# A change to a kernel

A Trainium2 kernel in raw Bass. Each change is traced through the code before it is run; then its result is given, and at the end why.

## The inputs

The reference program's inputs, by name, type and shape:

~~~text
L0_attn_x: float32 [2, 2048, 128]
L0_attn_Wq: float32 [8, 128, 128]
L0_attn_bq: float32 [8, 128]
L0_attn_Wk: float32 [8, 128, 128]
L0_attn_bk: float32 [8, 128]
L0_attn_Wv: float32 [8, 128, 128]
L0_attn_bv: float32 [8, 128]
L0_attn_Wo: float32 [8, 128, 128]
L0_attn_bo: float32 [8, 128]
L0_attn_ln1_s: float32 [8, 128]
L0_attn_ln1_b: float32 [8, 128]
L0_attn_Wf1: float32 [8, 128, 512]
L0_attn_bf1: float32 [8, 512]
L0_attn_Wf2: float32 [8, 512, 128]
L0_attn_bf2: float32 [8, 128]
L0_attn_ln2_s: float32 [8, 128]
L0_attn_ln2_b: float32 [8, 128]
L0_ffn_Wr: float32 [128, 8]
L0_ffn_W1: float32 [8, 128, 512]
L0_ffn_b1: float32 [8, 512]
L0_ffn_W2: float32 [8, 512, 128]
L0_ffn_b2: float32 [8, 128]
~~~

## The kernel

This version passes the check below. Parts that the changes do not touch are left out, as marked.

~~~python
import concourse.bass as bass
from concourse import mybir
from contextlib import ExitStack
L, D, F, E = 8, 128, 512, 8
T, P = 4096, 128
SEQ_TILES = 4
TS = 512
TILES = T // TS
STEPS = L * TILES
TT = T // P
MT = TT + E - 1
MTP = MT + 1
FC = F // P
EPS_LN, EPS_IN, EPS_Z = 1e-6, 1e-5, 1e-6
CQ, CK, CV, CF1 = 0, D, 2 * D, 3 * D
SCOLS = 3 * D + F
CO, CF2, CP = 0, D, D + F
BQ, BK, BV, BO, S1C, B1C, BF2, S2C, B2C, BF1 = range(10)
WCOLS = CP + 9 + FC
PAIRS = MTP // 2
MCOLS = 2 * F + FC
def build(nc, x, spack, wpack, wr, mpack, b2, out):
    f32, f32r, bf16, i32, u32 = mybir.dt.float32, mybir.dt.float32r, mybir.dt.bfloat16, mybir.dt.int32, mybir.dt.uint32
    ALU, ACT, AX = mybir.AluOpType, mybir.ActivationFunctionType, mybir.AxisListType
    ctx = ExitStack()
    with ctx:
        def sb(name, shape, dt=f32):
            return ctx.enter_context(nc.sbuf_tensor(name, shape, dt))
        def sem(name):
            return ctx.enter_context(nc.semaphore(name))
        xs = nc.dram_tensor("moe_in", (MTP * P, D), f32, kind="Internal").ap()
        ys = nc.dram_tensor("moe_out", (MTP * P, D), f32, kind="Internal").ap()
        x0 = sb("x0", [P, TT, D])
        xT = sb("xT", [P, T])
        w = sb("w", [P, 2, WCOLS])
        wst = sb("wst", [P, SCOLS])
        wh = sb("wh", [P, 2, SCOLS], f32r)
        wl = sb("wl", [P, 2, SCOLS], f32r)
        xh = sb("xh", [P, TS], f32r)
        xl = sb("xl", [P, TS], f32r)
        x1h = sb("x1h", [P, TS], f32r)
        x1l = sb("x1l", [P, TS], f32r)
        ident = sb("ident", [P, P])
        qz = sb("qz", [P, TILES, TS])
        mq = sb("mq", [P, 4, TS])
        kvz = sb("kvz", [P, 8, TS])
        kz, vz = kvz[:, 0:4, :], kvz[:, 4:8, :]
        xg = kvz[:, :, :].rearrange("p (t a) (b d) -> p (t a b) d", a=1, d=D)
        mk = sb("mk", [P, 4, TS])
# ... lines 50 to 53 left out
        ybuf = sb("ybuf", [P, 2, TS])
        nbuf = sb("nbuf", [P, 2, TS])
        x1 = sb("x1", [P, 2, TS])
        st = sb("st", [P, 2, 4, 6])
        ag = sb("ag", [P, 2, 4, 2])
# ... lines 59 to 62 left out
        kvp = sb("kvp", [P, TILES])
        ks = sb("ks", [P, 2, 6])
        nwo = sb("nwo", [P, 2, D])
        bo2 = sb("bo2", [P, 2])
# ... lines 67 to 94 left out
        ones_r = sb("ones_r", [1, P])
        wm = sb("wm", [P, 2, MCOLS])
        b2r = sb("b2r", [1, 2, D])
        mx = sb("mx", [P, 2, D])
        mxT = sb("mxT", [P, 2, D])
        mh = sb("mh", [P, 2, FC, P])
        my = sb("my", [P, 2, D])
        res = qz[:, 0:4, :].rearrange("p g (a d) -> p g a d", d=D)
        zero = nbuf[:, 0, :]
        B = [ctx.enter_context(nc.psum_tensor(f"bank{i}", [P, TS], f32)) for i in range(8)]
        QKV, OB, O2, TOK, FEAT, HB = B[0:2], B[2], B[3], B[4], B[5], B[6:8]
        in_x, in_w, in_r = [sem(f"in_x{i}") for i in range(4)], [sem(f"in_w{i}") for i in range(2)], sem("in_r")
        in_s, wh_d, wl_d, xh_d, xl_d, x1h_d, x1l_d = (sem(n) for n in ("in_s", "wh_d", "wl_d", "xh_d", "xl_d", "x1h_d", "x1l_d"))
        consts = sem("consts")
        st0_d, ag0_d, ve0_d, rs0_d, xn_d = sem("st0_d"), sem("ag0_d"), sem("ve0_d"), sem("rs0_d"), sem("xn_d")
        xn_T, xT_d, logits_d, rchain, rexp = sem("xn_T"), sem("xT_d"), sem("logits_d"), sem("rchain"), sem("rexp")
        rdiff, onehot_d, counts_d, slots_d, expid_d = sem("rdiff"), sem("onehot_d"), sem("counts_d"), sem("slots_d"), sem("expid_d")
        zeroed, scattered, gathered = sem("zeroed"), sem("scattered"), sem("gathered")
        m_w = [sem(f"m_w{i}") for i in range(2)]
        m_T, m_xT, m_f1, m_h, m_f2, m_y, m_st = sem("m_T"), sem("m_xT"), sem("m_f1"), sem("m_h"), sem("m_f2"), sem("m_y"), sem("m_st")
        qkv_mm, qkv_ev, min_d, exp_d = sem("qkv_mm"), sem("qkv_ev"), sem("min_d"), sem("exp_d")
        K_d, KV_d, Q_d, cchain, coef_d, nwo_d, bo_mm, bo_d = (sem(n) for n in
            ("K_d", "KV_d", "Q_d", "cchain", "coef_d", "nwo_d", "bo_mm", "bo_d"))
        ln_d, s_d, eq_d = sem("ln_d"), sem("s_d"), sem("eq_d")
        o_mm, o_gelu, h_mm, h_gelu, f2_mm, f2_gelu = (sem(n) for n in ("o_mm", "o_gelu", "h_mm", "h_gelu", "f2_mm", "f2_gelu"))
        y_d, tok_d, bn_d, ag_d, ve_d, rs_d, nrm_d, feat_d, xo_d = ([sem(f"{n}{i}") for i in (1, 2)] for n in
            ("y_d", "tok_d", "bn_d", "ag_d", "ve_d", "rs_d", "nrm_d", "feat_d", "xo_d"))
        fin_T, fin_r1, fin_r2, fin_st = sem("fin_T"), sem("fin_r1"), sem("fin_r2"), [sem(f"fin_st{i}") for i in range(4)]
        block = ctx.enter_context(nc.Block())
        LOOP = range(2, 50)
        def steps(eng, step, first=-6):
            for j in range(first, LOOP.start):
                step(j, lambda k: 0)
            with eng.Fori(0, len(LOOP) // 16, 1) as turn:
                scaled = {k: eng.snap(turn * int(16 * k)) for k in (0.125, 0.25, 5 / 16, 1, 1.25, 2, 3, 4, 5, 15)}
                n = scaled.get
                for j in range(LOOP.start, LOOP.start + 16):
                    step(j, n)
            for j in range(LOOP.stop, STEPS + 2):
                step(j, lambda k: 0)
        def ok(i):
            return 0 <= i < STEPS
        def pair(j):
            if j == 0:
                return 0
            if j < LOOP.stop:
                k = (j - LOOP.start) % 16
                return 1 + 5 * ((j - LOOP.start) // 16) + (0, 2, 6, 8, 12).index(k) if j > 0 and k in (0, 2, 6, 8, 12) else None
            p = 1 + 5 * (len(LOOP) // 16) + (j - LOOP.stop) // 2
            return p if j % 2 == 0 and p < PAIRS else None
        def tile_of(i):
            return slice(i % TILES * TS, (i % TILES + 1) * TS)
        def lay(i):
            return i // TILES % 2
        def vec(i, c):
            return w[:, lay(i), CP + c:CP + c + 1]
        def seq(i):
            return i // SEQ_TILES % 2
        def nseq(i, n):
            return n(0.25) + i // SEQ_TILES + 1
        @block.sync
        def _(eng):
            for c in range(4):
                eng.dma_start(x0[:, 8 * c:8 * c + 8, :],
                              x[c * 1024:(c + 1) * 1024, :].rearrange("(a p) d -> p a d", p=P)).then_inc(in_x[c], 16)
            eng.dma_start(wrs[:, :], wr).then_inc(in_r, 16)
            eng.dma_start(wst[:, :], spack[0, :, :]).then_inc(in_s, 16)
            for m in range(2):
                eng.dma_start(w[:, m, :], wpack[m, :, :]).then_inc(in_w[m], 16)
            eng.wait_ge(consts, 1)
            xz = xs.rearrange("(p a) d -> p (a d)", p=P)
            for c in range(MTP * D // TS):
                eng.dma_start(xz[:, c * TS:(c + 1) * TS], zero).then_inc(zeroed, 16)
            def split_weights(m):
                eng.wait_ge(wl_d, m)
                eng.dma_start(wst[:, :], spack[bass.ds(m, 1), :, :].rearrange("l p c -> p (l c)")).then_inc(in_s, 16)
            def load_experts(row):
                for i in range(2):
                    ex = eng.value_load(exi[0:1, bass.ds(row + i, 1)], min_val=0, max_val=E - 1)
                    eng.dma_start(wm[:, i, :], mpack[bass.ds(ex, 1), :, :].rearrange("e p c -> p (e c)")).then_inc(m_w[i], 16)
                    eng.dma_start(b2r[0:1, i, :], b2[bass.ds(ex, 1), :]).then_inc(m_w[i], 16)
                    eng.dma_start(mx[:, i, :], xs[bass.ds((row + i) * P, P), :]).then_inc(m_w[i], 16)
            def step(j, n):
                if j == -1:
                    eng.wait_ge(expid_d, 1)
                    eng.wait_ge(scattered, 16 * TT)
                    load_experts(0)
                if j % TILES == TILES - 1 and 0 < (j + 9) // TILES < L:
                    split_weights(n(0.125) + (j + 9) // TILES)
                if (j + 7) % TILES == 0 and (j + 7) // TILES < L:
                    m = (j + 7) // TILES
                    if m >= 2:
                        eng.wait_ge(xo_d[1], n(1) + j - 1)
                        eng.dma_start(w[:, m % 2, :], wpack[bass.ds(n(0.125) + m, 1), :, :].rearrange("l p c -> p (l c)")).then_inc(in_w[m % 2], 16)
                p = pair(j)
                if p is not None:
                    eng.wait_ge(m_f2, n(5 / 16) + p + 1)
                    if p + 1 < PAIRS:
                        load_experts(n(5 / 16) * 2 + 2 * (p + 1))
                    eng.wait_ge(m_y, n(5 / 16) + p + 1)
                    eng.dma_start(ys[bass.ds((n(5 / 16) + p) * (2 * P), 2 * P), :].rearrange("(i p) d -> p i d", i=2), my[:, :, :]).then_inc(m_st, 16)
            steps(eng, step, first=-7)
            ov = out.rearrange("(g a p) d -> g p a d", p=P, a=4)
            for g in range(TILES):
                eng.wait_ge(fin_r2, 4 * (g + 1))
                eng.dma_start(ov[g], res[:, g % 4, :, :]).then_inc(fin_st[g % 4], 16)
            for g in range(4):
                eng.wait_ge(fin_st[g], 16 * TILES // 4)
        @block.gpsimd
        def _(eng):
            eng.memset(zero, 0.0).then_inc(consts, 1)
            eng.memset(ident[:, :], 0.0).then_inc(consts, 1)
            eng.memset(mhalf[:, :], -0.5).then_inc(consts, 1)
            eng.memset(epst[:, :], EPS_LN).then_inc(consts, 1)
            eng.memset(one[:, :], 1.0).then_inc(consts, 1)
            eng.memset(onesb[:, :], 1.0).then_inc(consts, 1)
            eng.memset(onest[:, :], 1.0).then_inc(consts, 1)
            eng.memset(ones_r[:, :], 1.0).then_inc(consts, 1)
            eng.iota(w8[:, :], [[-1, E]], base=E, channel_multiplier=0, allow_small_or_imprecise_dtypes=True).then_inc(consts, 1)
            eng.iota(tix[:, :], [[1, MTP]], base=0, channel_multiplier=0, allow_small_or_imprecise_dtypes=True).then_inc(consts, 1)
            eng.wait_ge(consts, 10)
            eng.affine_select(out=ident[:, :], in_=ident[:, :], compare_op=ALU.not_equal, fill=1.0,
                              base=0, pattern=[[-1, P]], channel_multiplier=1).then_inc(consts, 1)
            eng.affine_select(out=tri[:, :], in_=onesb[:, :], compare_op=ALU.is_gt, fill=0.0,
                              base=0, pattern=[[1, P]], channel_multiplier=-1).then_inc(consts, 1)
            eng.wait_ge(ag0_d, 1)
            eng.tensor_scalar(rs0[:, 0, :], ag0[:, :, 1], EPS_IN, 1.0, ALU.add, ALU.mult).then_inc(ve0_d, 1)
            eng.wait_ge(ve0_d, 1)
            eng.tensor_tensor(out=rs0[:, 1, :], in0=rs0[:, 0, :], in1=mhalf[:, :], op=ALU.pow).then_inc(rs0_d, 1)
            eng.wait_ge(slots_d, 1)
            eng.wait_ge(zeroed, 16 * (MTP * D // TS))
            for t in range(TT):
                eng.indirect_dma_start(xs, bass.IndirectOffsetOnAxis(ap=slot[:, t:t + 1], axis=0),
                                       xn[:, t, :], None).then_inc(scattered, 16)
            def norm_root(g, i, n):
                eng.wait_ge(ag_d[i], n(1) + g + 1)
                eng.tensor_tensor(out=ve[:, i, :], in0=ag[:, i, :, 1], in1=epst[:, :], op=ALU.add).then_inc(ve_d[i], 1)
                eng.wait_ge(ve_d[i], n(1) + g + 1)
                eng.tensor_tensor(out=rstd[:, i, :], in0=ve[:, i, :], in1=mhalf[:, 0:4], op=ALU.pow).then_inc(rs_d[i], 1)
            def lower(low, whole, high):
                return eng.tensor_tensor(out=low, in0=whole, in1=high.bitcast(f32), op=ALU.subtract)
            def step(j, n):
                a = j + 6
                if ok(a) and a % TILES == 0:
                    eng.wait_ge(wh_d, n(0.125) + a // TILES + 1)
                    lower(wl[:, lay(a), :], wst[:, :], wh[:, lay(a), :]).then_inc(wl_d, 1)
                if ok(j):
                    norm_root(j, 0, n)
                if ok(a):
                    eng.wait_ge(xh_d, n(1) + a + 1)
                    lower(xl[:, :], xT[:, tile_of(a)], xh[:, :]).then_inc(xl_d, 1)
                if ok(j):
                    eng.wait_ge(x1h_d, n(1) + j + 1)
                    lower(x1l[:, :], x1[:, j % 2, :], x1h[:, :]).then_inc(x1l_d, 1)
                if ok(j - 1):
                    norm_root(j - 1, 1, n)
                if j == 60:
                    eng.wait_ge(m_st, 16 * PAIRS)
                    eng.wait_ge(KV_d, STEPS)
                    for t in range(TT):
                        eng.indirect_dma_start(xg[:, t, :], None, ys,
                                               bass.IndirectOffsetOnAxis(ap=slot[:, t:t + 1], axis=0)).then_inc(gathered, 16)
            steps(eng, step)
        @block.scalar
        def _(eng):
# ... lines 260 to 264 left out
            def expert_gelus(p, n):
                nc.scalar.preload_act_table_set("gelu_and_others")
                for i in range(2):
                    eng.wait_ge(m_f1, n(5 / 16) * 2 + 2 * p + i + 1)
                    for f in range(FC):
                        last = eng.activation(mh[:, i, f, :], HB[i][:, f * P:(f + 1) * P], ACT.Gelu,
                                              bias=wm[:, i, 2 * F + f:2 * F + f + 1])
                    last.then_inc(m_h, 1)
                nc.scalar.preload_act_table_set("gelu_apprx_tanh_and_others")
            def step(j, n):
                if ok(j):
                    eng.wait_ge(o_mm, n(1) + j + 1)
                    eng.activation(OB[:, :], OB[:, :], ACT.Gelu_apprx_tanh, bias=bo2[:, seq(j):seq(j) + 1]).then_inc(o_gelu, 1)
                if ok(j - 1):
                    for f in range(FC):
                        eng.wait_ge(h_mm, n(4) + 4 * (j - 1) + f + 1)
                        eng.activation(hb[:, f, :], HB[f % 2][:, :], ACT.Gelu_apprx_tanh, bias=vec(j - 1, BF1 + f)).then_inc(h_gelu, 1)
                if ok(j - 2):
                    eng.wait_ge(feat_d[1], n(1) + j - 1)
                    eng.activation(xT[:, tile_of(j - 2)], FEAT[:, :], ACT.Identity, scale=vec(j - 2, S2C), bias=vec(j - 2, B2C)).then_inc(xo_d[1], 1)
                if j % 2:
                    window(j, n)
                if pair(j) is not None:
                    expert_gelus(pair(j), n)
                if ok(j - 1):
                    eng.wait_ge(f2_mm, n(1) + j)
                    eng.activation(O2[:, :], O2[:, :], ACT.Gelu_apprx_tanh, bias=vec(j - 1, BF2)).then_inc(f2_gelu, 1)
                if ok(j):
                    eng.wait_ge(feat_d[0], n(1) + j + 1)
                    eng.activation(x1[:, j % 2, :], FEAT[:, :], ACT.Identity, scale=vec(j, S1C), bias=vec(j, B1C)).then_inc(xo_d[0], 1)
                a = j + 6
                if ok(a):
                    if a >= 4:
                        eng.wait_ge(KV_d, n(1) + a - 3)
                        eng.wait_ge(Q_d, n(1) + a - 3)
                    for c, (dst, b) in enumerate(((kz[:, a % 4, :], BK), (qz[:, a % TILES, :], BQ), (vz[:, a % 4, :], BV))):
                        if j % 2 == 0 or c == 2:
                            eng.wait_ge(qkv_mm, n(3) + 3 * a + c + 1)
                            if c == 2:
                                eng.wait_ge(qkv_ev, n(3) + 3 * a + 2)
                            eng.activation(dst, QKV[(3 * a + c) % 2][:, :], ACT.Identity, bias=vec(a, b)).then_inc(qkv_ev, 1)
            def window(j, n):
                ap = [a for a in (j + 4, j + 5) if ok(a)]
                sp = [g for g in (j + 1, j + 2) if ok(g)]
                if ap or sp:
                    nc.scalar.preload_act_table_set("natural_log_exp_and_others")
                for a in ap:
                    eng.wait_ge(min_d, n(2) + 2 * a + 2)
                    eng.activation(mk[:, a % 4, :], mk[:, a % 4, :], ACT.Exp).then_inc(exp_d, 1)
                    eng.activation(mq[:, a % 4, :], mq[:, a % 4, :], ACT.Exp).then_inc(exp_d, 1)
                for g in sp:
                    eng.wait_ge(Q_d, n(1) + g + 1)
                    if j == -1 and g == 0:
                        eng.wait_ge(scattered, 16 * TT)
                    if g % SEQ_TILES == 0:
                        eng.wait_ge(coef_d, nseq(g, n))
                    eng.activation(sz[:, g % 4, :], qz[:, g % TILES, :], ACT.Ln, scale=ks[:, seq(g), 2:3], bias=one[:, 0:1]).then_inc(ln_d, 1)
                for g in sp:
                    eng.wait_ge(ln_d, n(1) + g + 1)
                    eng.activation(sz[:, g % 4, :], sz[:, g % 4, :], ACT.Exp, scale=-1.0).then_inc(s_d, 1)
                if ap or sp:
                    nc.scalar.preload_act_table_set("gelu_apprx_tanh_and_others")
            steps(eng, step)
        @block.vector
        def _(eng):
# ... lines 330 to 341 left out
            def link(ins):
                chain[0] += 1
                ins.then_inc(rchain, 1)
                eng.wait_ge(rchain, chain[0])
# ... lines 346 to 379 left out
                link(eng.scalar_tensor_tensor(out=exf[:, :], in0=tix[:, :], scalar=ntf[0:1, 3, e:e + 1],
                                              in1=exf[:, :], op0=ALU.is_ge, op1=ALU.add))
            eng.tensor_copy(exi[:, :], exf[:, :]).then_inc(expid_d, 1)
            def upper(high, whole):
                return eng.tensor_copy(high, whole)
            def add(g, i, n):
                if i == 0:
                    eng.wait_ge(o_gelu, n(1) + g + 1)
                    eng.tensor_tensor(out=ybuf[:, 0, :], in0=OB[:, :], in1=xT[:, tile_of(g)], op=ALU.add).then_inc(y_d[0], 1)
                else:
                    eng.wait_ge(f2_gelu, n(1) + g + 1)
                    eng.tensor_tensor(out=ybuf[:, 1, :], in0=O2[:, :], in1=x1[:, g % 2, :], op=ALU.add).then_inc(y_d[1], 1)
            def moments(g, i, n):
                eng.wait_ge(tok_d[i], n(1) + g + 1)
                for c in range(4):
                    last = eng.bn_stats(st[:, i, c, :], TOK[:, c * P:(c + 1) * P])
                last.then_inc(bn_d[i], 1)
                eng.wait_ge(in_x[0], 16)
                eng.wait_ge(bn_d[i], n(1) + g + 1)
                for c in range(4):
                    last = eng.bn_aggr(ag[:, i, c, :], st[:, i, c, :])
                last.then_inc(ag_d[i], 1)
            def scale(g, i, n):
                eng.wait_ge(rs_d[i], n(1) + g + 1)
                for c in range(4):
                    last = eng.tensor_scalar(nbuf[:, i, c * P:(c + 1) * P], TOK[:, c * P:(c + 1) * P], ag[:, i, c, 0:1],
                                             rstd[:, i, c:c + 1], ALU.subtract, ALU.mult)
                last.then_inc(nrm_d[i], 1)
            def sums(a, n):
                eng.wait_ge(exp_d, n(2) + 2 * a + 2)
                eng.scalar_tensor_tensor(out=mk[:, a % 4, :], in0=kz[:, a % 4, :], scalar=1.0, in1=mk[:, a % 4, :],
                                         op0=ALU.add, op1=ALU.max, accum_out=kp[:, a % TILES:a % TILES + 1]).then_inc(K_d, 1)
                eng.tensor_scalar(mq[:, a % 4, :], mq[:, a % 4, :], -1.0, 1.0, ALU.add, ALU.add).then_inc(eq_d, 1)
                eng.wait_ge(eq_d, n(1) + a + 1)
                eng.scalar_tensor_tensor(out=qz[:, a % TILES, :], in0=qz[:, a % TILES, :], scalar=1.0, in1=mq[:, a % 4, :],
                                         op0=ALU.add, op1=ALU.max).then_inc(Q_d, 1)
                eng.wait_ge(K_d, n(1) + a + 1)
                eng.wait_ge(qkv_ev, n(3) + 3 * a + 3)
                eng.scalar_tensor_tensor(out=vz[:, a % 4, :], in0=vz[:, a % 4, :], scalar=1.0, in1=mk[:, a % 4, :],
                                         op0=ALU.mult, op1=ALU.mult, accum_out=kvp[:, a % TILES:a % TILES + 1]).then_inc(KV_d, 1)
            def coefficients(a, n):
                s = seq(a)
                first = a % TILES - 3
                def nth(k):
                    return n(1.25) + 5 * (a // SEQ_TILES) + k
                eng.wait_ge(KV_d, n(1) + a + 1)
                eng.tensor_reduce(ks[:, s, 0:1], kp[:, first:first + 4], AX.X, ALU.add).then_inc(cchain, 1)
                eng.tensor_reduce(ks[:, s, 1:2], kvp[:, first:first + 4], AX.X, ALU.add).then_inc(cchain, 1)
                eng.wait_ge(cchain, nth(2))
                eng.tensor_scalar(ks[:, s, 2:3], ks[:, s, 0:1], 1.0 / EPS_Z, None, ALU.mult).then_inc(coef_d, 1)
                eng.tensor_scalar(ks[:, s, 3:4], ks[:, s, 0:1], 1e-30, None, ALU.max).then_inc(cchain, 1)
                eng.wait_ge(cchain, nth(3))
                eng.reciprocal(ks[:, s, 4:5], ks[:, s, 3:4]).then_inc(cchain, 1)
                eng.wait_ge(cchain, nth(4))
                eng.tensor_tensor(out=ks[:, s, 5:6], in0=ks[:, s, 1:2], in1=ks[:, s, 4:5], op=ALU.mult).then_inc(cchain, 1)
                eng.wait_ge(cchain, nth(5))
                eng.tensor_scalar(nwo[:, s, :], w[:, lay(a), CO:CO + D], ks[:, s, 5:6], -1.0, ALU.mult, ALU.mult).then_inc(nwo_d, 1)
            def step(j, n):
                a, p, g = j + 6, pair(j), j + 1
                if ok(a) and a % TILES == 0:
                    eng.wait_ge(in_s, n(2) + 2 * a + 16)
                    upper(wh[:, lay(a), :], wst[:, :]).then_inc(wh_d, 1)
                if ok(j):
                    add(j, 0, n)
                    moments(j, 0, n)
                if p is not None:
                    eng.wait_ge(m_T, n(5 / 16) + p + 1)
                    eng.tensor_copy(mxT[:, :, :], OB[:, 0:2 * P].rearrange("p (i t) -> p i t", i=2)).then_inc(m_xT, 1)
                if ok(a):
                    if a >= TILES:
                        eng.wait_ge(xo_d[1], n(1) + a - TILES + 1)
                    else:
                        eng.wait_ge(xT_d, a + 1)
                    if a >= 1:
                        eng.wait_ge(qkv_mm, n(3) + 3 * a)
                    upper(xh[:, :], xT[:, tile_of(a)]).then_inc(xh_d, 1)
                if ok(j):
                    if j == 0:
                        eng.wait_ge(zeroed, 16 * (MTP * D // TS))
                    scale(j, 0, n)
                if j % 2:
                    for b in (j + 4, j + 5):
                        if ok(b):
                            sums(b, n)
                            if b % SEQ_TILES == 3:
                                coefficients(b, n)
                if ok(a) and j % 2:
                    for c, (dst, b) in enumerate(((kz[:, a % 4, :], BK), (qz[:, a % TILES, :], BQ))):
                        eng.wait_ge(qkv_mm, n(3) + 3 * a + c + 1)
                        eng.tensor_scalar(dst, QKV[(3 * a + c) % 2][:, :], vec(a, b), None, ALU.add).then_inc(qkv_ev, 1)
                if ok(j - 1):
                    add(j - 1, 1, n)
                if ok(j):
                    eng.wait_ge(xo_d[0], n(1) + j + 1)
                    upper(x1h[:, :], x1[:, j % 2, :]).then_inc(x1h_d, 1)
                if p is not None:
                    eng.wait_ge(m_f2, n(5 / 16) + p + 1)
                    if p >= 1:
                        eng.wait_ge(m_st, n(5) + 16 * p)
                    eng.tensor_copy(my[:, :, :], OB[:, 0:2 * D].rearrange("p (i d) -> p i d", i=2)).then_inc(m_y, 1)
                if ok(g) and g % SEQ_TILES == 0:
                    eng.wait_ge(bo_mm, nseq(g, n))
                    eng.tensor_scalar(bo2[:, seq(g):seq(g) + 1], OB[:, 0:1], vec(g, BO), None, ALU.add).then_inc(bo_d, 1)
                if ok(a):
                    eng.wait_ge(qkv_ev, n(3) + 3 * a + 1)
                    eng.tensor_scalar(mk[:, a % 4, :], kz[:, a % 4, :], 0.0, None, ALU.min).then_inc(min_d, 1)
                    eng.wait_ge(qkv_ev, n(3) + 3 * a + 2)
                    eng.tensor_scalar(mq[:, a % 4, :], qz[:, a % TILES, :], 0.0, None, ALU.min).then_inc(min_d, 1)
                if ok(j - 1):
                    moments(j - 1, 1, n)
                    scale(j - 1, 1, n)
            steps(eng, step)
            for g in range(TILES):
                eng.wait_ge(fin_T, 4 * (g + 1))
# ... lines 494 to 505 left out
        def _(eng):
# ... lines 507 to 522 left out
            def W(i, c, width=D):
                return w[:, lay(i), c:c + width]
            def to_tokens(g, i, n):
                eng.wait_ge(y_d[i], n(1) + g + 1)
                if i == 0 and g >= 2:
                    eng.wait_ge(nrm_d[1], n(1) + g - 1)
                if i == 1 and g + 1 < STEPS:
                    eng.wait_ge(nrm_d[0], n(1) + g + 2)
                for c in range(4):
                    last = eng.transpose(TOK[:, c * P:(c + 1) * P], ybuf[:, i, c * P:(c + 1) * P], ident[:, :])
                last.then_inc(tok_d[i], 1)
            def to_features(g, i, n):
                eng.wait_ge(nrm_d[i], n(1) + g + 1)
                if i == 0 and g >= 2:
                    eng.wait_ge(xo_d[1], n(1) + g - 1)
                if i == 1:
                    eng.wait_ge(xo_d[0], n(1) + (g + 2 if g + 1 < STEPS else g + 1))
                for c in range(4):
                    last = eng.transpose(FEAT[:, c * P:(c + 1) * P], nbuf[:, i, c * P:(c + 1) * P], ident[:, :])
                last.then_inc(feat_d[i], 1)
            def split_product(out, i, c, high, low):
                eng.matmul(out, wh[:, lay(i), c:c + P], high, start=True, stop=False)
                eng.matmul(out, wh[:, lay(i), c:c + P], low, start=False, stop=False)
                return eng.matmul(out, wl[:, lay(i), c:c + P], high, start=False, stop=True)
            def expert_rows(p, n):
                for i in range(2):
                    eng.wait_ge(m_w[i], n(15) + 48 * p + 48)
                if p >= 1:
                    eng.wait_ge(m_y, n(5 / 16) + p)
                for i in range(2):
                    last = eng.transpose(OB[:, i * P:(i + 1) * P], mx[:, i, :], ident[:, :])
                last.then_inc(m_T, 1)
            def expert_up(p, n):
                eng.wait_ge(m_xT, n(5 / 16) + p + 1)
                for i in range(2):
                    for f in range(FC):
                        last = eng.matmul(HB[i][:, f * P:(f + 1) * P], wm[:, i, f * P:(f + 1) * P], mxT[:, i, :],
                                          start=True, stop=True)
                    last.then_inc(m_f1, 1)
            def expert_down(p, n):
                for i in range(2):
                    eng.wait_ge(m_h, n(5 / 16) * 2 + 2 * p + i + 1)
                    for f in range(FC):
                        eng.matmul(OB[:, i * D:(i + 1) * D], mh[:, i, f, :], wm[:, i, F + f * D:F + (f + 1) * D],
                                   start=(f == 0), stop=False)
                    last = eng.matmul(OB[:, i * D:(i + 1) * D], ones_r[:, :], b2r[:, i, :], start=False, stop=True)
                last.then_inc(m_f2, 1)
            def project(a, c, n):
                if a % TILES == 0 and c == 0:
                    eng.wait_ge(in_w[lay(a)], n(1) + a // (2 * TILES) * 16 + 16)
                    eng.wait_ge(wl_d, n(0.125) + a // TILES + 1)
                if c == 0:
                    eng.wait_ge(xl_d, n(1) + a + 1)
                if 3 * a + c >= 2:
                    eng.wait_ge(qkv_ev, n(3) + 3 * a + c - 1)
                split_product(QKV[(3 * a + c) % 2][:, :], a, (CK, CQ, CV)[c], xh[:, :], xl[:, :]).then_inc(qkv_mm, 1)
            def step(j, n):
                if ok(j):
                    eng.wait_ge(s_d, n(1) + j + 1)
                    if j % SEQ_TILES == 0:
                        eng.wait_ge(nwo_d, nseq(j, n))
                        eng.wait_ge(bo_d, nseq(j, n))
                    if j >= 1:
                        eng.wait_ge(y_d[0], n(1) + j)
                    eng.matmul(OB[:, :], nwo[:, seq(j), :], sz[:, j % 4, :], start=True, stop=True).then_inc(o_mm, 1)
                if ok(j - 1):
                    g = j - 1
                    eng.wait_ge(x1l_d, n(1) + g + 1)
                    for f in range(FC):
                        if 4 * g + f >= 2:
                            eng.wait_ge(h_gelu, n(4) + 4 * g + f - 1)
                        split_product(HB[f % 2][:, :], g, CF1 + f * P, x1h[:, :], x1l[:, :]).then_inc(h_mm, 1)
                if ok(j):
                    to_tokens(j, 0, n)
                if ok(j - 2):
                    to_features(j - 2, 1, n)
                p = pair(j)
                if p is not None:
                    expert_rows(p, n)
                if ok(j - 1):
                    if g >= 1:
                        eng.wait_ge(y_d[1], n(1) + g)
                    for f in range(FC):
                        if f == 2 and p is not None:
                            eng.wait_ge(h_gelu, n(4) + 4 * g + FC)
                            expert_up(p, n)
                        eng.wait_ge(h_gelu, n(4) + 4 * g + f + 1)
                        last = eng.matmul(O2[:, :], W(g, CF2 + f * D), hb[:, f, :], start=(f == 0), stop=(f == FC - 1))
                    last.then_inc(f2_mm, 1)
                elif p is not None:
                    expert_up(p, n)
                if ok(j):
                    to_features(j, 0, n)
                a = j + 6
                if ok(a):
                    project(a, 0, n)
                    project(a, 1, n)
                if p is not None:
                    expert_down(p, n)
                g = j + 1
                if p is not None:
                    eng.wait_ge(m_y, n(5 / 16) + p + 1)
                if ok(g) and g % SEQ_TILES == 0:
                    eng.wait_ge(nwo_d, nseq(g, n))
                    if j >= 0:
                        eng.wait_ge(y_d[0], n(1) + j + 1)
                    eng.matmul(OB[:, 0:1], W(g, CO), ks[:, seq(g), 5:6], start=True, stop=True).then_inc(bo_mm, 1)
                if ok(j - 1):
                    to_tokens(j - 1, 1, n)
                if ok(a):
                    project(a, 2, n)
            steps(eng, step)
            for g in range(TILES):
                eng.wait_ge(xo_d[1], STEPS - TILES + g + 1)
# ... lines 637 to 640 left out
def kernel(**inputs):
# ... lines 642 to 658 left out
    args = [nc.dram_tensor(n, v.shape, mb.dt.from_np(v.dtype), kind="ExternalInput").ap() for n, v in arrays.items()]
    o = nc.dram_tensor("out", (T, D), mb.dt.float32, kind="ExternalOutput").ap()
# ... lines 661 to 664 left out
~~~

## The check

Each version is built for the chip and then run in the instruction-level simulator with its race detector on. The run must end, and the outputs must be finite and agree with the reference within bounds. A version can fail by a data race, a semaphore race, a deadlock, NaN or inf, wrong values, a read of memory that it has not written, or a refusal by the build. The simulator fills memory that was never written with NaN and refuses most reads of bytes that still belong to an earlier tile.

## Change 1, to the kernel above

~~~diff
--- before.py
+++ after.py
@@ -41,6 +41,7 @@
         x1h = sb("x1h", [P, TS], f32r)
         x1l = sb("x1l", [P, TS], f32r)
         ident = sb("ident", [P, P])
+        nil = sb("nil", [P, SCOLS])
         qz = sb("qz", [P, TILES, TS])
         mq = sb("mq", [P, 4, TS])
         kvz = sb("kvz", [P, 8, TS])
@@ -100,9 +101,9 @@
         mh = sb("mh", [P, 2, FC, P])
         my = sb("my", [P, 2, D])
         res = qz[:, 0:4, :].rearrange("p g (a d) -> p g a d", d=D)
-        zero = nbuf[:, 0, :]
+        zero = nil[:, 0:TS]
         B = [ctx.enter_context(nc.psum_tensor(f"bank{i}", [P, TS], f32)) for i in range(8)]
-        QKV, OB, O2, TOK, FEAT, HB = B[0:2], B[2], B[3], B[4], B[5], B[6:8]
+        QKV, OB, O2, TOK, HB = B[0:2], B[2], B[3], B[4:6], B[6:8]
         in_x, in_w, in_r = [sem(f"in_x{i}") for i in range(4)], [sem(f"in_w{i}") for i in range(2)], sem("in_r")
         in_s, wh_d, wl_d, xh_d, xl_d, x1h_d, x1l_d = (sem(n) for n in ("in_s", "wh_d", "wl_d", "xh_d", "xl_d", "x1h_d", "x1l_d"))
         consts = sem("consts")
@@ -202,7 +203,7 @@
                 eng.wait_ge(fin_st[g], 16 * TILES // 4)
         @block.gpsimd
         def _(eng):
-            eng.memset(zero, 0.0).then_inc(consts, 1)
+            eng.memset(nil[:, :], 0.0).then_inc(consts, 1)
             eng.memset(ident[:, :], 0.0).then_inc(consts, 1)
             eng.memset(mhalf[:, :], -0.5).then_inc(consts, 1)
             eng.memset(epst[:, :], EPS_LN).then_inc(consts, 1)
@@ -231,23 +232,30 @@
                 eng.tensor_tensor(out=ve[:, i, :], in0=ag[:, i, :, 1], in1=epst[:, :], op=ALU.add).then_inc(ve_d[i], 1)
                 eng.wait_ge(ve_d[i], n(1) + g + 1)
                 eng.tensor_tensor(out=rstd[:, i, :], in0=ve[:, i, :], in1=mhalf[:, 0:4], op=ALU.pow).then_inc(rs_d[i], 1)
-            def lower(low, whole, high):
-                return eng.tensor_tensor(out=low, in0=whole, in1=high.bitcast(f32), op=ALU.subtract)
+            def split(high, low, whole, count, high_sem, low_sem):
+                eng.tensor_tensor(out=high, in0=whole, in1=nil[:, 0:whole.shape[1]], op=ALU.add).then_inc(high_sem, 1)
+                eng.wait_ge(high_sem, count)
+                eng.tensor_tensor(out=low, in0=whole, in1=high.bitcast(f32), op=ALU.subtract).then_inc(low_sem, 1)
             def step(j, n):
                 a = j + 6
                 if ok(a) and a % TILES == 0:
-                    eng.wait_ge(wh_d, n(0.125) + a // TILES + 1)
-                    lower(wl[:, lay(a), :], wst[:, :], wh[:, lay(a), :]).then_inc(wl_d, 1)
+                    eng.wait_ge(in_s, n(2) + 2 * a + 16)
+                    split(wh[:, lay(a), :], wl[:, lay(a), :], wst[:, :], n(0.125) + a // TILES + 1, wh_d, wl_d)
+                if ok(j - 2):
+                    norm_root(j - 2, 1, n)
                 if ok(j):
                     norm_root(j, 0, n)
                 if ok(a):
-                    eng.wait_ge(xh_d, n(1) + a + 1)
-                    lower(xl[:, :], xT[:, tile_of(a)], xh[:, :]).then_inc(xl_d, 1)
-                if ok(j):
-                    eng.wait_ge(x1h_d, n(1) + j + 1)
-                    lower(x1l[:, :], x1[:, j % 2, :], x1h[:, :]).then_inc(x1l_d, 1)
-                if ok(j - 1):
-                    norm_root(j - 1, 1, n)
+                    if a >= TILES:
+                        eng.wait_ge(xo_d[1], n(1) + a - TILES + 1)
+                    else:
+                        eng.wait_ge(xT_d, a + 1)
+                    if a >= 1:
+                        eng.wait_ge(qkv_mm, n(3) + 3 * a)
+                    split(xh[:, :], xl[:, :], xT[:, tile_of(a)], n(1) + a + 1, xh_d, xl_d)
+                if ok(j):
+                    eng.wait_ge(xo_d[0], n(1) + j + 1)
+                    split(x1h[:, :], x1l[:, :], x1[:, j % 2, :], n(1) + j + 1, x1h_d, x1l_d)
                 if j == 60:
                     eng.wait_ge(m_st, 16 * PAIRS)
                     eng.wait_ge(KV_d, STEPS)
@@ -279,9 +287,9 @@
                     for f in range(FC):
                         eng.wait_ge(h_mm, n(4) + 4 * (j - 1) + f + 1)
                         eng.activation(hb[:, f, :], HB[f % 2][:, :], ACT.Gelu_apprx_tanh, bias=vec(j - 1, BF1 + f)).then_inc(h_gelu, 1)
-                if ok(j - 2):
+                if ok(j - 2) and j % 2 == 0:
                     eng.wait_ge(feat_d[1], n(1) + j - 1)
-                    eng.activation(xT[:, tile_of(j - 2)], FEAT[:, :], ACT.Identity, scale=vec(j - 2, S2C), bias=vec(j - 2, B2C)).then_inc(xo_d[1], 1)
+                    eng.activation(xT[:, tile_of(j - 2)], OB[:, :], ACT.Identity, scale=vec(j - 2, S2C), bias=vec(j - 2, B2C)).then_inc(xo_d[1], 1)
                 if j % 2:
                     window(j, n)
                 if pair(j) is not None:
@@ -289,9 +297,9 @@
                 if ok(j - 1):
                     eng.wait_ge(f2_mm, n(1) + j)
                     eng.activation(O2[:, :], O2[:, :], ACT.Gelu_apprx_tanh, bias=vec(j - 1, BF2)).then_inc(f2_gelu, 1)
-                if ok(j):
+                if ok(j) and j % 2 == 0:
                     eng.wait_ge(feat_d[0], n(1) + j + 1)
-                    eng.activation(x1[:, j % 2, :], FEAT[:, :], ACT.Identity, scale=vec(j, S1C), bias=vec(j, B1C)).then_inc(xo_d[0], 1)
+                    eng.activation(x1[:, j % 2, :], OB[:, :], ACT.Identity, scale=vec(j, S1C), bias=vec(j, B1C)).then_inc(xo_d[0], 1)
                 a = j + 6
                 if ok(a):
                     if a >= 4:
@@ -380,8 +388,6 @@
                 link(eng.scalar_tensor_tensor(out=exf[:, :], in0=tix[:, :], scalar=ntf[0:1, 3, e:e + 1],
                                               in1=exf[:, :], op0=ALU.is_ge, op1=ALU.add))
             eng.tensor_copy(exi[:, :], exf[:, :]).then_inc(expid_d, 1)
-            def upper(high, whole):
-                return eng.tensor_copy(high, whole)
             def add(g, i, n):
                 if i == 0:
                     eng.wait_ge(o_gelu, n(1) + g + 1)
@@ -392,7 +398,7 @@
             def moments(g, i, n):
                 eng.wait_ge(tok_d[i], n(1) + g + 1)
                 for c in range(4):
-                    last = eng.bn_stats(st[:, i, c, :], TOK[:, c * P:(c + 1) * P])
+                    last = eng.bn_stats(st[:, i, c, :], TOK[i][:, c * P:(c + 1) * P])
                 last.then_inc(bn_d[i], 1)
                 eng.wait_ge(in_x[0], 16)
                 eng.wait_ge(bn_d[i], n(1) + g + 1)
@@ -402,21 +408,23 @@
             def scale(g, i, n):
                 eng.wait_ge(rs_d[i], n(1) + g + 1)
                 for c in range(4):
-                    last = eng.tensor_scalar(nbuf[:, i, c * P:(c + 1) * P], TOK[:, c * P:(c + 1) * P], ag[:, i, c, 0:1],
+                    last = eng.tensor_scalar(nbuf[:, i, c * P:(c + 1) * P], TOK[i][:, c * P:(c + 1) * P], ag[:, i, c, 0:1],
                                              rstd[:, i, c:c + 1], ALU.subtract, ALU.mult)
                 last.then_inc(nrm_d[i], 1)
             def sums(a, n):
-                eng.wait_ge(exp_d, n(2) + 2 * a + 2)
+                eng.wait_ge(exp_d, n(2) + 2 * a + 1)
                 eng.scalar_tensor_tensor(out=mk[:, a % 4, :], in0=kz[:, a % 4, :], scalar=1.0, in1=mk[:, a % 4, :],
                                          op0=ALU.add, op1=ALU.max, accum_out=kp[:, a % TILES:a % TILES + 1]).then_inc(K_d, 1)
+                eng.wait_ge(K_d, n(1) + a + 1)
+                eng.wait_ge(qkv_ev, n(3) + 3 * a + 3)
+                eng.scalar_tensor_tensor(out=vz[:, a % 4, :], in0=vz[:, a % 4, :], scalar=1.0, in1=mk[:, a % 4, :],
+                                         op0=ALU.mult, op1=ALU.mult, accum_out=kvp[:, a % TILES:a % TILES + 1]).then_inc(KV_d, 1)
+            def queries(a, n):
+                eng.wait_ge(exp_d, n(2) + 2 * a + 2)
                 eng.tensor_scalar(mq[:, a % 4, :], mq[:, a % 4, :], -1.0, 1.0, ALU.add, ALU.add).then_inc(eq_d, 1)
                 eng.wait_ge(eq_d, n(1) + a + 1)
                 eng.scalar_tensor_tensor(out=qz[:, a % TILES, :], in0=qz[:, a % TILES, :], scalar=1.0, in1=mq[:, a % 4, :],
                                          op0=ALU.add, op1=ALU.max).then_inc(Q_d, 1)
-                eng.wait_ge(K_d, n(1) + a + 1)
-                eng.wait_ge(qkv_ev, n(3) + 3 * a + 3)
-                eng.scalar_tensor_tensor(out=vz[:, a % 4, :], in0=vz[:, a % 4, :], scalar=1.0, in1=mk[:, a % 4, :],
-                                         op0=ALU.mult, op1=ALU.mult, accum_out=kvp[:, a % TILES:a % TILES + 1]).then_inc(KV_d, 1)
             def coefficients(a, n):
                 s = seq(a)
                 first = a % TILES - 3
@@ -435,59 +443,52 @@
                 eng.wait_ge(cchain, nth(5))
                 eng.tensor_scalar(nwo[:, s, :], w[:, lay(a), CO:CO + D], ks[:, s, 5:6], -1.0, ALU.mult, ALU.mult).then_inc(nwo_d, 1)
             def step(j, n):
-                a, p, g = j + 6, pair(j), j + 1
-                if ok(a) and a % TILES == 0:
-                    eng.wait_ge(in_s, n(2) + 2 * a + 16)
-                    upper(wh[:, lay(a), :], wst[:, :]).then_inc(wh_d, 1)
+                a, p, g, b = j + 6, pair(j), j + 1, j + 4
                 if ok(j):
                     add(j, 0, n)
+                if ok(j - 2):
+                    moments(j - 2, 1, n)
+                if ok(j):
                     moments(j, 0, n)
+                if ok(j - 2):
+                    scale(j - 2, 1, n)
                 if p is not None:
                     eng.wait_ge(m_T, n(5 / 16) + p + 1)
-                    eng.tensor_copy(mxT[:, :, :], OB[:, 0:2 * P].rearrange("p (i t) -> p i t", i=2)).then_inc(m_xT, 1)
-                if ok(a):
-                    if a >= TILES:
-                        eng.wait_ge(xo_d[1], n(1) + a - TILES + 1)
-                    else:
-                        eng.wait_ge(xT_d, a + 1)
-                    if a >= 1:
-                        eng.wait_ge(qkv_mm, n(3) + 3 * a)
-                    upper(xh[:, :], xT[:, tile_of(a)]).then_inc(xh_d, 1)
-                if ok(j):
-                    if j == 0:
-                        eng.wait_ge(zeroed, 16 * (MTP * D // TS))
+                    eng.tensor_copy(mxT[:, :, :], QKV[a % 2][:, 0:2 * P].rearrange("p (i t) -> p i t", i=2)).then_inc(m_xT, 1)
+                if ok(j - 2) and j % 2:
+                    eng.wait_ge(feat_d[1], n(1) + j - 1)
+                    eng.tensor_scalar(xT[:, tile_of(j - 2)], OB[:, :], vec(j - 2, S2C), vec(j - 2, B2C), ALU.mult, ALU.add).then_inc(xo_d[1], 1)
+                if ok(j):
                     scale(j, 0, n)
-                if j % 2:
-                    for b in (j + 4, j + 5):
-                        if ok(b):
-                            sums(b, n)
-                            if b % SEQ_TILES == 3:
-                                coefficients(b, n)
+                if ok(b):
+                    sums(b, n)
+                    if b % SEQ_TILES == 3:
+                        coefficients(b, n)
+                    queries(b, n)
+                if ok(j) and j % 2:
+                    eng.wait_ge(feat_d[0], n(1) + j + 1)
+                    eng.tensor_scalar(x1[:, j % 2, :], OB[:, :], vec(j, S1C), vec(j, B1C), ALU.mult, ALU.add).then_inc(xo_d[0], 1)
                 if ok(a) and j % 2:
-                    for c, (dst, b) in enumerate(((kz[:, a % 4, :], BK), (qz[:, a % TILES, :], BQ))):
+                    if a >= 4:
+                        eng.wait_ge(KV_d, n(1) + a - 3)
+                    for c, (dst, v) in enumerate(((kz[:, a % 4, :], BK), (qz[:, a % TILES, :], BQ))):
                         eng.wait_ge(qkv_mm, n(3) + 3 * a + c + 1)
-                        eng.tensor_scalar(dst, QKV[(3 * a + c) % 2][:, :], vec(a, b), None, ALU.add).then_inc(qkv_ev, 1)
-                if ok(j - 1):
-                    add(j - 1, 1, n)
-                if ok(j):
-                    eng.wait_ge(xo_d[0], n(1) + j + 1)
-                    upper(x1h[:, :], x1[:, j % 2, :]).then_inc(x1h_d, 1)
-                if p is not None:
-                    eng.wait_ge(m_f2, n(5 / 16) + p + 1)
-                    if p >= 1:
-                        eng.wait_ge(m_st, n(5) + 16 * p)
-                    eng.tensor_copy(my[:, :, :], OB[:, 0:2 * D].rearrange("p (i d) -> p i d", i=2)).then_inc(m_y, 1)
-                if ok(g) and g % SEQ_TILES == 0:
-                    eng.wait_ge(bo_mm, nseq(g, n))
-                    eng.tensor_scalar(bo2[:, seq(g):seq(g) + 1], OB[:, 0:1], vec(g, BO), None, ALU.add).then_inc(bo_d, 1)
+                        eng.tensor_scalar(dst, QKV[(3 * a + c) % 2][:, :], vec(a, v), None, ALU.add).then_inc(qkv_ev, 1)
                 if ok(a):
                     eng.wait_ge(qkv_ev, n(3) + 3 * a + 1)
                     eng.tensor_scalar(mk[:, a % 4, :], kz[:, a % 4, :], 0.0, None, ALU.min).then_inc(min_d, 1)
                     eng.wait_ge(qkv_ev, n(3) + 3 * a + 2)
                     eng.tensor_scalar(mq[:, a % 4, :], qz[:, a % TILES, :], 0.0, None, ALU.min).then_inc(min_d, 1)
+                if p is not None:
+                    eng.wait_ge(m_f2, n(5 / 16) + p + 1)
+                    if p >= 1:
+                        eng.wait_ge(m_st, n(5) + 16 * p)
+                    eng.tensor_copy(my[:, :, :], QKV[(a + 1) % 2][:, 0:2 * D].rearrange("p (i d) -> p i d", i=2)).then_inc(m_y, 1)
+                if ok(g) and g % SEQ_TILES == 0:
+                    eng.wait_ge(bo_mm, nseq(g, n))
+                    eng.tensor_scalar(bo2[:, seq(g):seq(g) + 1], QKV[(a + 1) % 2][:, 0:1], vec(g, BO), None, ALU.add).then_inc(bo_d, 1)
                 if ok(j - 1):
-                    moments(j - 1, 1, n)
-                    scale(j - 1, 1, n)
+                    add(j - 1, 1, n)
             steps(eng, step)
             for g in range(TILES):
                 eng.wait_ge(fin_T, 4 * (g + 1))
@@ -524,33 +525,31 @@
                 return w[:, lay(i), c:c + width]
             def to_tokens(g, i, n):
                 eng.wait_ge(y_d[i], n(1) + g + 1)
-                if i == 0 and g >= 2:
-                    eng.wait_ge(nrm_d[1], n(1) + g - 1)
-                if i == 1 and g + 1 < STEPS:
-                    eng.wait_ge(nrm_d[0], n(1) + g + 2)
-                for c in range(4):
-                    last = eng.transpose(TOK[:, c * P:(c + 1) * P], ybuf[:, i, c * P:(c + 1) * P], ident[:, :])
+                if g >= 1:
+                    eng.wait_ge(nrm_d[i], n(1) + g)
+                for c in range(4):
+                    last = eng.transpose(TOK[i][:, c * P:(c + 1) * P], ybuf[:, i, c * P:(c + 1) * P], ident[:, :])
                 last.then_inc(tok_d[i], 1)
             def to_features(g, i, n):
                 eng.wait_ge(nrm_d[i], n(1) + g + 1)
                 if i == 0 and g >= 2:
                     eng.wait_ge(xo_d[1], n(1) + g - 1)
-                if i == 1:
-                    eng.wait_ge(xo_d[0], n(1) + (g + 2 if g + 1 < STEPS else g + 1))
-                for c in range(4):
-                    last = eng.transpose(FEAT[:, c * P:(c + 1) * P], nbuf[:, i, c * P:(c + 1) * P], ident[:, :])
+                if i == 1 and g + 2 >= STEPS:
+                    eng.wait_ge(xo_d[0], STEPS)
+                    eng.wait_ge(xo_d[1], g)
+                for c in range(4):
+                    last = eng.transpose(OB[:, c * P:(c + 1) * P], nbuf[:, i, c * P:(c + 1) * P], ident[:, :])
                 last.then_inc(feat_d[i], 1)
             def split_product(out, i, c, high, low):
                 eng.matmul(out, wh[:, lay(i), c:c + P], high, start=True, stop=False)
                 eng.matmul(out, wh[:, lay(i), c:c + P], low, start=False, stop=False)
                 return eng.matmul(out, wl[:, lay(i), c:c + P], high, start=False, stop=True)
-            def expert_rows(p, n):
+            def expert_rows(p, a, n):
                 for i in range(2):
                     eng.wait_ge(m_w[i], n(15) + 48 * p + 48)
-                if p >= 1:
-                    eng.wait_ge(m_y, n(5 / 16) + p)
+                eng.wait_ge(qkv_ev, n(3) + 3 * a - 1)
                 for i in range(2):
-                    last = eng.transpose(OB[:, i * P:(i + 1) * P], mx[:, i, :], ident[:, :])
+                    last = eng.transpose(QKV[a % 2][:, i * P:(i + 1) * P], mx[:, i, :], ident[:, :])
                 last.then_inc(m_T, 1)
             def expert_up(p, n):
                 eng.wait_ge(m_xT, n(5 / 16) + p + 1)
@@ -559,13 +558,14 @@
                         last = eng.matmul(HB[i][:, f * P:(f + 1) * P], wm[:, i, f * P:(f + 1) * P], mxT[:, i, :],
                                           start=True, stop=True)
                     last.then_inc(m_f1, 1)
-            def expert_down(p, n):
+            def expert_down(p, a, n):
+                eng.wait_ge(qkv_ev, n(3) + 3 * a + 2)
                 for i in range(2):
                     eng.wait_ge(m_h, n(5 / 16) * 2 + 2 * p + i + 1)
                     for f in range(FC):
-                        eng.matmul(OB[:, i * D:(i + 1) * D], mh[:, i, f, :], wm[:, i, F + f * D:F + (f + 1) * D],
+                        eng.matmul(QKV[(a + 1) % 2][:, i * D:(i + 1) * D], mh[:, i, f, :], wm[:, i, F + f * D:F + (f + 1) * D],
                                    start=(f == 0), stop=False)
-                    last = eng.matmul(OB[:, i * D:(i + 1) * D], ones_r[:, :], b2r[:, i, :], start=False, stop=True)
+                    last = eng.matmul(QKV[(a + 1) % 2][:, i * D:(i + 1) * D], ones_r[:, :], b2r[:, i, :], start=False, stop=True)
                 last.then_inc(m_f2, 1)
             def project(a, c, n):
                 if a % TILES == 0 and c == 0:
@@ -577,60 +577,56 @@
                     eng.wait_ge(qkv_ev, n(3) + 3 * a + c - 1)
                 split_product(QKV[(3 * a + c) % 2][:, :], a, (CK, CQ, CV)[c], xh[:, :], xl[:, :]).then_inc(qkv_mm, 1)
             def step(j, n):
+                a, p, g = j + 6, pair(j), j - 1
                 if ok(j):
                     eng.wait_ge(s_d, n(1) + j + 1)
                     if j % SEQ_TILES == 0:
                         eng.wait_ge(nwo_d, nseq(j, n))
                         eng.wait_ge(bo_d, nseq(j, n))
                     if j >= 1:
-                        eng.wait_ge(y_d[0], n(1) + j)
+                        eng.wait_ge(xo_d[0], n(1) + j)
                     eng.matmul(OB[:, :], nwo[:, seq(j), :], sz[:, j % 4, :], start=True, stop=True).then_inc(o_mm, 1)
-                if ok(j - 1):
-                    g = j - 1
+                if ok(g):
                     eng.wait_ge(x1l_d, n(1) + g + 1)
-                    for f in range(FC):
+                for f in range(FC):
+                    if f == 2 and ok(j - 2):
+                        to_tokens(j - 2, 1, n)
+                    if ok(g):
                         if 4 * g + f >= 2:
                             eng.wait_ge(h_gelu, n(4) + 4 * g + f - 1)
                         split_product(HB[f % 2][:, :], g, CF1 + f * P, x1h[:, :], x1l[:, :]).then_inc(h_mm, 1)
                 if ok(j):
                     to_tokens(j, 0, n)
-                if ok(j - 2):
-                    to_features(j - 2, 1, n)
-                p = pair(j)
                 if p is not None:
-                    expert_rows(p, n)
-                if ok(j - 1):
-                    if g >= 1:
-                        eng.wait_ge(y_d[1], n(1) + g)
-                    for f in range(FC):
-                        if f == 2 and p is not None:
-                            eng.wait_ge(h_gelu, n(4) + 4 * g + FC)
+                    expert_rows(p, a, n)
+                if ok(g) and g >= 1:
+                    eng.wait_ge(y_d[1], n(1) + g)
+                for f in range(FC):
+                    if f == 2:
+                        if ok(j - 2):
+                            to_features(j - 2, 1, n)
+                        if p is not None:
+                            if ok(g):
+                                eng.wait_ge(h_gelu, n(4) + 4 * g + FC)
                             expert_up(p, n)
+                    if ok(g):
                         eng.wait_ge(h_gelu, n(4) + 4 * g + f + 1)
                         last = eng.matmul(O2[:, :], W(g, CF2 + f * D), hb[:, f, :], start=(f == 0), stop=(f == FC - 1))
-                    last.then_inc(f2_mm, 1)
-                elif p is not None:
-                    expert_up(p, n)
+                        if f == FC - 1:
+                            last.then_inc(f2_mm, 1)
                 if ok(j):
                     to_features(j, 0, n)
-                a = j + 6
                 if ok(a):
-                    project(a, 0, n)
-                    project(a, 1, n)
+                    if pair(j - 1) is not None:
+                        eng.wait_ge(m_y, n(5 / 16) + pair(j - 1) + 1)
+                    for c in range(3):
+                        project(a, c, n)
                 if p is not None:
-                    expert_down(p, n)
-                g = j + 1
-                if p is not None:
-                    eng.wait_ge(m_y, n(5 / 16) + p + 1)
-                if ok(g) and g % SEQ_TILES == 0:
-                    eng.wait_ge(nwo_d, nseq(g, n))
-                    if j >= 0:
-                        eng.wait_ge(y_d[0], n(1) + j + 1)
-                    eng.matmul(OB[:, 0:1], W(g, CO), ks[:, seq(g), 5:6], start=True, stop=True).then_inc(bo_mm, 1)
-                if ok(j - 1):
-                    to_tokens(j - 1, 1, n)
-                if ok(a):
-                    project(a, 2, n)
+                    expert_down(p, a, n)
+                if ok(j + 1) and (j + 1) % SEQ_TILES == 0:
+                    eng.wait_ge(nwo_d, nseq(j + 1, n))
+                    eng.wait_ge(qkv_ev, n(3) + min(3 * a + 2, 3 * STEPS))
+                    eng.matmul(QKV[(a + 1) % 2][:, 0:1], W(j + 1, CO), ks[:, seq(j + 1), 5:6], start=True, stop=True).then_inc(bo_mm, 1)
             steps(eng, step)
             for g in range(TILES):
                 eng.wait_ge(xo_d[1], STEPS - TILES + g + 1)
~~~

### Trace

1. Hunks in order.
 - `nil` is a new SBUF buffer of [P, SCOLS]; `zero` becomes a view of it instead of `nbuf[:, 0, :]`.
 - `FEAT` disappears, and `TOK` becomes two banks, B[4:6].
 - The gpsimd memset now covers `nil`.
 - `lower` becomes `split` on gpsimd, which makes both halves (`wh`/`wl`, `xh`/`xl`, `x1h`/`x1l`). `norm_root` for half 1 moves to `j - 2`.
 - Scalar evicts features from OB only at even j.
 - On vector, `upper` is removed, `sums` is cut into `sums` and `queries`, and one b = j + 4 is handled per step instead of a pair at odd j. Vector evicts features at odd j, and the expert copies and `bo2` now read QKV banks.
 - On tensor, `to_tokens` uses `TOK[i]` and `to_features` writes OB. `expert_rows`, `expert_down` and the bias product use QKV banks, and the three projections run together.

2. `nil`: `eng.memset(nil[:, :], 0.0).then_inc(consts, 1)` is the first gpsimd increment, and sync's `wait_ge(consts, 1)` still stands before the zeroing DMAs. gpsimd passes `consts >= 10` before any `split`, so `nil` is written before it is read. Its widths, 896 for weights and 512 for tiles, fit SCOLS = 3*128 + 512 = 896. All split operands are in SBUF. Since `zero` no longer aliases `nbuf`, the removed `zeroed` wait on vector guarded nothing that remains. `nil` grows SBUF by 3584 bytes a partition; left-out allocations prevent a total.

3. Weights: can gpsimd overwrite `wh[:, 0, :]` at a = 16 (j = 10) while layer 0 is still in use? The last reader is CF1 of g = 7, on PE at j = 8. At step 9 gpsimd waited for `xo_d[0] >= 10`, whose producer waited for `feat_d[0] >= 10`, issued by PE in step 9. Matmuls start and complete in program order, as the Trainium skill states under "TensorE: Matmul & The Clock Gate", so the readers are done.

4. OB at step j = 10: `o_mm` waits for `xo_d[0] >= 10`, so features of tile 9 have been read out. Gelu and `add(10, 0)` read OB. `to_features(8, 1)` waits for `nrm_d[1] >= 9`, which vector produces in `scale(8, 1)`, after `add(10, 0)` in its program. `to_features(10, 0)` then waits for `xo_d[1] >= 9`. Each overwrite follows the last reader. At the tail, g = 62 and 63 wait for `xo_d[0] >= 64` and `xo_d[1] >= g`, which closes the bank there too.

5. Does the half-1 chain deadlock? `add(j - 1, 1)` ends vector step j. PE issues `to_tokens(j - 1, 1)` in step j + 1 inside the CF1 loop, before `to_tokens(j + 1, 0)`. Vector takes `moments(j - 1, 1)` then `moments(j + 1, 0)`, and gpsimd runs its roots in the same order. Each wait names earlier work. The window at odd j produces exponentials for j + 4 and j + 5, so `sums(j + 4)` finds its input at either parity.

6. Expert banks, j = 2, a = 8, p = 1: `expert_rows` uses QKV[0] and waits for `qkv_ev >= 23`, so index 22 (bank 0) is evicted. `expert_up` waits for `m_xT` before project(8, 0) reuses bank 0. `expert_down` uses QKV[1] after `qkv_ev >= 26`, index 25 being bank 1. At j = 3 `pair(j - 1)` forces `m_y >= 2` before project(9, 0) into bank 1. The last pairs fall at j = 50 to 56, a up to 62, so counts stay under 192. The bias product runs only at odd j and pairs only at even j; `bo_d` is awaited in step j + 1 before project.

7. `qkv_ev` has two incrementing engines. Scalar does all three evictions of even a and c = 2 of odd a; vector does c = 0 and 1 of odd a. Is vector's eviction (a, 0) ordered after scalar's eviction (a - 1, 2)? In the version before, `sums(j + 5)`, that is a - 1, ran on vector ahead of it with `wait_ge(qkv_ev, n(3) + 3 * a + 3)`, evaluated at a - 1, at every odd j including j = -5 (tile 0, `qkv_ev >= 3`). That wait has moved: `sums` now handles j + 4 only, which is a - 2.

8. Are other orderings left for j >= 0? At j = 1, vector first runs `add(1, 0)`, which waits for `o_gelu >= 2`. Scalar issues that after all of step 0, and its queue is strict FIFO, so the eviction is behind it. At j = -3, `sums(1)` waits for `exp_d >= 3`, produced in scalar's window of step -3, after scalar's step -4 eviction (2, 2). At j = -1, `sums(3)` gives the same cover through `exp_d >= 7`. These close.

9. At j = -5, a = 1: `add`, `moments` and `scale` are off since ok(-5) is false, b = -1 is not ok, p is None, and `a >= 4` is false. The first vector work is `eng.wait_ge(qkv_mm, 4)` and the bias add with `.then_inc(qkv_ev, 1)`. In step -6 vector waited only for `qkv_ev` 1 and 2. Could `qkv_mm >= 4` carry the order? PE's project(1, 0) is index 3 and waits for `qkv_ev >= 3 + 0 - 1 = 2`, met by (0, 0) and (0, 1). Its `xl_d >= 2` comes from gpsimd, which waited for `xT_d >= 2` and `qkv_mm >= 3`, none of which follows scalar's eviction (0, 2). So nothing does.

10. Consequence: scalar's (0, 2), reading QKV[0] after `qkv_mm >= 3`, and vector's (1, 0), reading QKV[1] after `qkv_mm >= 4`, are concurrent. PE's project(1, 1), index 4 into QKV[0], waits for `qkv_ev >= 3`. The third increment may be either one. If it is vector's, PE overwrites bank 0 while scalar still reads it. Usual timing likely has scalar finish first, since a split and three matmuls lie between, but no semaphore says so.

11. Weighing: the banks, weights, OB chain and expert traffic close. The fault is at `qkv_ev` in the prologue, where a wait for 3 can be met by increments of two unordered engines, because the `sums` wait for tile a - 1 no longer precedes vector's eviction at j = -5. It should be met very early, as a semaphore race. The dependent PSUM overlap in bank 0 ranks second, since it needs an unlikely schedule. The forecast is a semaphore race.

Verdict before the run: it fails with a semaphore race (chance of passing: 13 in 100).

### Result

The version failed with a semaphore race.

~~~text
SemaphoreRace: DVE (I-3256) increments semaphore 143:qkv_ev from 3 to 4 and is not ordered after PE (I-5604)'s wait for it >= 3, which can be met by Activation (I-1639) (incremented it to 3) and also by this update: on hardware the wait may pass after either.
~~~

## Trying a fix

Step 9 found it: DVE's I-3256 is vector's bias add for (1, 0) at j = -5, Activation's I-1639 is likely scalar's (0, 2), and PE's I-5604 waits for `qkv_ev` >= 3 before project(1, 1). Vector must first wait for tile a - 1's three evictions.

~~~diff
--- before.py
+++ after.py
@@ -472,4 +472,5 @@
                     if a >= 4:
                         eng.wait_ge(KV_d, n(1) + a - 3)
+                    eng.wait_ge(qkv_ev, n(3) + 3 * a)
                     for c, (dst, v) in enumerate(((kz[:, a % 4, :], BK), (qz[:, a % TILES, :], BQ))):
                         eng.wait_ge(qkv_mm, n(3) + 3 * a + c + 1)
~~~

The wait for 3 * a puts vector's first increment of odd a after scalar's (a - 1, 2); scalar's (a, 2) already waits for vector's two. All `qkv_ev` increments are then in one order. Scalar's (a - 1, 2) needs only vector work of earlier steps, so no cycle appears. The `xo_d` counts, also shared by two engines, are ordered through PE's waits. A later fault that the early stop hid remains the main risk. Chance of passing: 77 in 100.

The patched version passed the check.

The pass confirms that the added wait clears the reported race and brings no deadlock; it is not a run on a chip. The patch cures the fault and keeps the whole change. It gives up the overlap of vector's (1, 0) with scalar's (0, 2); at the later odd j, by step 8, that order already held.

## Why change 1 failed

The deciding rule is that an increment which a wait did not count, and which by its amount could meet it in place of a counted one, is safe only when it is ordered after that wait, or after the increments that the wait counted. Before the change, `sums` for j + 5 gave the second order at every odd j.

A run on a chip could go wrong: PE might write bank 0 while scalar still reads it, which the Trainium skill's PSUM page says raises `PSUM_COLLISION` with wrong data (not run).

The trace in hindsight. The forecast was right. Steps 7, 9 and 10 decided it: the lost `sums` wait, the check that `qkv_mm >= 4` does not carry the order, and the count of 3 that either engine could complete.

The result settles step 2's open space total, since the version built and ran. Step 10's "Usual timing likely has scalar finish first" was a guess; the run shows Activation making the count 3. The bank 0 overlap that step 10 named cannot come about in the patched version, where vector waits for scalar's eviction first.

To carry over. When a change moves a wait on a semaphore that two engines increment, recompute every remaining path to the later increment, from the increments that a wait counts or from that wait itself, above all at the first trips, where guards such as `ok(b)` and `ok(j)` switch off the waits that order them later.
